# Phase-0 layer norm fed from pre-transposed x rows, with moments broadcast through DRAM, in place of PE transposes for chunks 2 to 7

A Trainium2 kernel in raw Bass, reviewed for correctness before it was run.

## The reference

~~~python
import numpy as np
import jax
import jax.numpy as jnp
def _softmax(x, axis=-1):
    return jax.nn.softmax(x, axis=axis)
def _gelu(x):
    return jax.nn.gelu(x, approximate=True)
def _silu(x):
    return jax.nn.silu(x)
def _sigmoid(x):
    return jax.nn.sigmoid(x)
def _layernorm(x, axis=-1, eps=1e-05):
    m = jnp.mean(x, axis=axis, keepdims=True)
    v = jnp.var(x, axis=axis, keepdims=True)
    return (x - m) / jnp.sqrt(v + eps)
def _scatter_add(tgt, idx, src, axis=0):
    return tgt.at[idx].add(src)
def _segment_sum(src, seg, n):
    return jax.ops.segment_sum(src, seg, n)
kernel_name = 'mk_macaron_d1_jaxref_r8_b32a26'
def setup_inputs(seed: int=0):
    np.random.seed(seed)
    _w = jnp.asarray
    def _L0_attn_setup():
        import jax, jax.numpy as jnp
        import numpy as np
        D_MODEL = 256
        N_HEADS = 16
        HEAD_DIM = D_MODEL // N_HEADS
        ROPE_THETA = 10000.0
        BATCH = 2
        SEQ_LEN = 256
        def _apply_rope(x):
            S = x.shape[2]
            inv_freq = 1.0 / ROPE_THETA ** (jnp.arange(0, HEAD_DIM, 2, dtype=jnp.float32) / HEAD_DIM)
            t = jnp.arange(S, dtype=jnp.float32)
            freqs = jnp.outer(t, inv_freq)
            cos = jnp.cos(freqs)
            sin = jnp.sin(freqs)
            x1 = x[..., 0::2]
            x2 = x[..., 1::2]
            rot = jnp.stack([x1 * cos - x2 * sin, x1 * sin + x2 * cos], axis=-1)
            return rot.reshape(x.shape)
        key = jax.random.key(seed)
        ks = jax.random.split(key, 5)
        scale = 1.0 / np.sqrt(D_MODEL)
        x = jax.random.normal(ks[0], (BATCH, SEQ_LEN, D_MODEL), dtype=jnp.float32)
        Wq = jax.random.normal(ks[1], (D_MODEL, D_MODEL), dtype=jnp.float32) * scale
        Wk = jax.random.normal(ks[2], (D_MODEL, D_MODEL), dtype=jnp.float32) * scale
        Wv = jax.random.normal(ks[3], (D_MODEL, D_MODEL), dtype=jnp.float32) * scale
        Wo = jax.random.normal(ks[4], (D_MODEL, D_MODEL), dtype=jnp.float32) * scale
        return {'x': x, 'Wq': Wq, 'Wk': Wk, 'Wv': Wv, 'Wo': Wo}
    _L0_attn_in = _L0_attn_setup()
    def _L0_ffn_setup():
        import jax, jax.numpy as jnp
        import numpy as np
        EPS = 1e-08
        def _bit_quant(w):
            scale = jnp.maximum(jnp.mean(jnp.abs(w)), EPS)
            w_ternary = jnp.clip(jnp.round(w / scale), -1.0, 1.0)
            return w + jax.lax.stop_gradient(w_ternary - w)
        key = jax.random.key(seed)
        k = jax.random.split(key, 5)
        emb, dff = (256, 1024)
        B, S = (4, 256)
        x = jax.random.normal(k[0], (B, S, emb), dtype=jnp.float32)
        w1 = jax.random.normal(k[1], (dff, emb), dtype=jnp.float32) * 0.02
        b1 = jax.random.normal(k[2], (dff,), dtype=jnp.float32) * 0.02
        w2 = jax.random.normal(k[3], (emb, dff), dtype=jnp.float32) * 0.02
        b2 = jax.random.normal(k[4], (emb,), dtype=jnp.float32) * 0.02
        return {'x': x, 'w1': w1, 'b1': b1, 'w2': w2, 'b2': b2}
    _L0_ffn_in = _L0_ffn_setup()
    _d = {'L0_attn_x': _L0_attn_in['x'], 'L0_attn_Wq': _L0_attn_in['Wq'], 'L0_attn_Wk': _L0_attn_in['Wk'], 'L0_attn_Wv': _L0_attn_in['Wv'], 'L0_attn_Wo': _L0_attn_in['Wo'], 'L0_ffn_w1': _L0_ffn_in['w1'], 'L0_ffn_b1': _L0_ffn_in['b1'], 'L0_ffn_w2': _L0_ffn_in['w2'], 'L0_ffn_b2': _L0_ffn_in['b2']}
    _x0 = _d['L0_attn_x']
    _d['L0_attn_x'] = jax.random.normal(jax.random.fold_in(jax.random.key(seed), 1), (16, 256, 256), dtype=_x0.dtype)
    del _x0
    return _d
def reference(L0_attn_x, L0_attn_Wq, L0_attn_Wk, L0_attn_Wv, L0_attn_Wo, L0_ffn_w1, L0_ffn_b1, L0_ffn_w2, L0_ffn_b2):
    def _L0_attn_ref(x, Wq, Wk, Wv, Wo):
        import jax, jax.numpy as jnp
        import numpy as np
        D_MODEL = 256
        N_HEADS = 16
        HEAD_DIM = D_MODEL // N_HEADS
        ROPE_THETA = 10000.0
        BATCH = 2
        SEQ_LEN = 256
        def _apply_rope(x):
            S = x.shape[2]
            inv_freq = 1.0 / ROPE_THETA ** (jnp.arange(0, HEAD_DIM, 2, dtype=jnp.float32) / HEAD_DIM)
            t = jnp.arange(S, dtype=jnp.float32)
            freqs = jnp.outer(t, inv_freq)
            cos = jnp.cos(freqs)
            sin = jnp.sin(freqs)
            x1 = x[..., 0::2]
            x2 = x[..., 1::2]
            rot = jnp.stack([x1 * cos - x2 * sin, x1 * sin + x2 * cos], axis=-1)
            return rot.reshape(x.shape)
        B, S, _ = x.shape
        q = (x @ Wq.T).reshape(B, S, N_HEADS, HEAD_DIM).transpose(0, 2, 1, 3)
        k = (x @ Wk.T).reshape(B, S, N_HEADS, HEAD_DIM).transpose(0, 2, 1, 3)
        v = (x @ Wv.T).reshape(B, S, N_HEADS, HEAD_DIM).transpose(0, 2, 1, 3)
        q = _apply_rope(q)
        k = _apply_rope(k)
        scores = jnp.einsum('bhqd,bhkd->bhqk', q, k) / np.sqrt(HEAD_DIM).astype(np.float32)
        causal = jnp.tril(jnp.ones((S, S), dtype=bool))
        scores = jnp.where(causal, scores, -jnp.inf)
        attn = jax.nn.softmax(scores, axis=-1)
        out = jnp.einsum('bhqk,bhkd->bhqd', attn, v)
        out = out.transpose(0, 2, 1, 3).reshape(B, S, N_HEADS * HEAD_DIM)
        return out @ Wo.T
    def _L0_ffn_ref(x, w1, b1, w2, b2):
        import jax, jax.numpy as jnp
        import numpy as np
        EPS = 1e-08
        def _bit_quant(w):
            scale = jnp.maximum(jnp.mean(jnp.abs(w)), EPS)
            w_ternary = jnp.clip(jnp.round(w / scale), -1.0, 1.0)
            return w + jax.lax.stop_gradient(w_ternary - w)
        w1q = _bit_quant(w1)
        w2q = _bit_quant(w2)
        h = jnp.einsum('bsd,fd->bsf', x, w1q) + b1
        h = jax.nn.gelu(h, approximate=False)
        return jnp.einsum('bsf,df->bsd', h, w2q) + b2
    x = L0_attn_x
    x = x + 0.5 * _L0_ffn_ref(_layernorm(x, axis=-1), L0_ffn_w1, L0_ffn_b1, L0_ffn_w2, L0_ffn_b2)
    x = x + _L0_attn_ref(_layernorm(x, axis=-1), L0_attn_Wq, L0_attn_Wk, L0_attn_Wv, L0_attn_Wo)
    x = x + 0.5 * _L0_ffn_ref(_layernorm(x, axis=-1), L0_ffn_w1, L0_ffn_b1, L0_ffn_w2, L0_ffn_b2)
    return x
_drawn_inputs = setup_inputs
def setup_inputs(seed=0):
    import zlib
    import numpy as np
    out = dict(_drawn_inputs(seed))
    spreads = {}
    factors = {'L0_attn_Wq': 8.0,
     'L0_attn_Wk': 8.0,
     'L0_attn_Wv': 8.0,
     'L0_attn_Wo': 8.0,
     'L0_ffn_b1': 8.0,
     'L0_ffn_b2': 200.0}
    for name, (base, spread) in spreads.items():
        noise = np.random.default_rng([zlib.crc32(name.encode()), seed]).standard_normal(out[name].shape)
        drawn = base * np.exp(spread * noise) if base else spread * noise
        out[name] = jnp.asarray(drawn.astype(out[name].dtype))
    for name, factor in factors.items():
        out[name] = (out[name] * factor).astype(out[name].dtype)
    return out
~~~

## The kernel before

This version passed the check below.

Parts that the change does not touch are left out, as marked.

~~~python
import concourse.bass as bass
from concourse import mybir
from collections import namedtuple
from contextlib import ExitStack
import numpy as np
F32 = mybir.dt.float32
F32R = mybir.dt.float32r
BF16 = mybir.dt.bfloat16
ALU = mybir.AluOpType
ACT = mybir.ActivationFunctionType
AX = mybir.AxisListType
P = 128
BATCH, SEQ, D, F, HEADS = 16, 256, 256, 1024, 16
HD = D // HEADS
KC = D // P
FC = F // P
AHEAD, BEGUN = 7, 4
TILES = BATCH * SEQ // P
CT = 4
CHUNKS = TILES // CT
LAST = CHUNKS - 1
CN = CT * P
QT = SEQ // P
GROUPS = HEADS // 4
BY_ACT = (0, 2, 4, 7)
BY_DVE = (1, 3, 5, 6)
MORE_BY_ACT = FC - len(BY_ACT)
LN_EPS = 1e-5
QUANT_EPS = 1e-8
MASKED = -1e30
PARTS = 3
SLOTS = 6
HALF_ARRAY = 64
HALVES = P // HALF_ARRAY
FENCE = SEQ // HALF_ARRAY - 1
SPLIT = SLOTS * HD
SCORED = FENCE + SPLIT
ROWS = SCORED + PARTS
def macaron_kernel(nc, x, w1t, b1, w2t, b2, wqk, wv, wo, rope_cos, rope_sin, out):
    ctx = ExitStack()
    with ctx:
        def sb(name, shape, dt=F32):
            return ctx.enter_context(nc.sbuf_tensor(name, shape, dt))
        def bank(name):
            return ctx.enter_context(nc.psum_tensor(name, [P, 512], F32))
        def sem(name):
            return ctx.enter_context(nc.semaphore(name))
        banks = [bank(f"bank{i}") for i in range(8)]
        scratch = nc.dram_tensor("qk_slots", (BATCH, 2, SLOTS, 2, HD // 2, HEADS, SEQ), BF16, kind="Internal").ap()
        rden_dram = nc.dram_tensor("rden_slots", (BATCH, 2, 4 * KC * SEQ), F32, kind="Internal").ap()
        heads_dram = nc.dram_tensor("head_slots", (BATCH, 2, 4, 2 * HD, KC * SEQ), F32, kind="Internal").ap()
        res = sb("res", [P, TILES, D])
        w1q = sb("w1q", [P, KC, F], F32R)
        w2q = sb("w2q", [P, FC, D], F32R)
        b1c = sb("b1c", [P, FC])
        b2h = sb("b2h", [P, D])
        wqk_hi, wqk_lo = sb("wqk_hi", [P, KC, 2 * D], F32R), sb("wqk_lo", [P, KC, 2 * D], F32R)
        wv_hi, wv_lo = sb("wv_hi", [P, KC, D], F32R), sb("wv_lo", [P, KC, D], F32R)
# ... lines 59 to 63 left out
        mask_qk = sb("mask_qk", [P, P], BF16)
        mask_kq = sb("mask_kq", [P, P], BF16)
        ones_mean = sb("ones_mean", [P, P])
        att_t = [sb(f"att_t{n}", [P, KC, SEQ], F32R) for n in ("_hi", "_lo")]
        pad_cols = sb("pad_cols", [P, HD])
        stats = sb("stats", [P, CT, 6])
        both = sb("both", [P, CT, 2])
        apart = sb("apart", [P, CT])
        variance = sb("variance", [P, CT])
        mean = sb("mean", [P, CT])
        minus_half = sb("minus_half", [P, CT])
        rstd = sb("rstd", [P, CT])
        shift = sb("shift", [P, CT])
        xn = sb("xn", [P, CT, D])
        xt_hi, xt_lo = sb("xt_hi", [P, KC, CN], F32R), sb("xt_lo", [P, KC, CN], F32R)
        wsum = sb("wsum", [P, 32])
        wsum2 = sb("wsum2", [P, 4])
        wtot = sb("wtot", [P, 2])
        thr = sb("thr", [P, 2, 2])
        w1_in, w2_in = [sem(f"w1_in{k}") for k in range(KC)], sem("w2_in")
        bias_in, attw_in, x_in = sem("bias_in"), sem("attw_in"), sem("x_in")
        const_ready, b2_ready = sem("const_ready"), sem("b2_ready")
        attw_hi, attw_lo = sem("attw_hi"), sem("attw_lo")
        s_fold, s_fold2, s_tot, s_mean, s_thr, s_low1, s_low, s_quant = (sem(n) for n in (
            "w1_fold", "w2_fold", "w_tot", "w_mean", "w_thr", "w1_low", "w2_low", "w_quant"))
        ln_stat, ln_mom, ln_rstd, xn_ready = (sem(n) for n in (
            "ln_stat", "ln_mom", "ln_rstd", "xn_ready"))
        x0_shift = sem("x0_shift")
        xt_ps, xt_hi_s, xt_lo_s = sem("xt_ps"), sem("xt_hi_s"), sem("xt_lo_s")
        h_ready, g_ready, ghi_s, ghi_act, glo_s = sem("h_ready"), sem("g_ready"), sem("ghi_s"), sem("ghi_act"), sem("glo_s")
        y_ready, y_done, xb_ready = sem("y_ready"), sem("y_done"), sem("xb_ready")
        out_s, wo_done = sem("out_s"), sem("att_wo_done")
        by_cos, by_sin, rot, rest = (sb(n, [P, 2, 2 * SEQ]) for n in ("by_cos", "by_sin", "rot", "rest"))
        few = by_cos[0:PARTS, 0, :].bitcast(BF16)
        fence_q, fence_k, minus_rows = (few[:, i * SEQ:(i + 1) * SEQ] for i in range(3))
        rows_in = [sem(f"att_rows_in{p}") for p in range(2)]
        parts = [sb("parts0", [P, 2, PARTS, 2 * SEQ], BF16)]
        den, rden = (sb(n, [P, 2, KC * SEQ * 4 // P]) for n in ("den", "rden"))
# ... lines 102 to 105 left out
        def normaliser(pool, step, done, n, tiles):
            t = slice(0, tiles)
            mean_e, mean_o = stats[:, t, 1], stats[:, t, 4]
            pool.tensor_tensor(both[:, t, :], stats[:, t, 1:3], stats[:, t, 4:6], ALU.add).then_inc(step, 1)
            pool.tensor_tensor(apart[:, t], mean_e, mean_o, ALU.subtract).then_inc(step, 1)
            pool.wait_ge(step, 5 * n + 2)
            pool.tensor_tensor(apart[:, t], apart[:, t], apart[:, t], ALU.mult).then_inc(step, 1)
            pool.tensor_scalar(variance[:, t], both[:, t, 1], 4.0 / D, 4.0 * LN_EPS, ALU.mult, ALU.add).then_inc(step, 1)
            pool.tensor_scalar(mean[:, t], both[:, t, 0], 0.5, None, ALU.mult)
            pool.wait_ge(step, 5 * n + 4)
            pool.tensor_tensor(variance[:, t], variance[:, t], apart[:, t], ALU.add).then_inc(step, 1)
            pool.wait_ge(step, 5 * n + 5)
            pool.tensor_tensor(rstd[:, t], variance[:, t], minus_half[:, t], ALU.pow).then_inc(done, 1)
            pool.wait_ge(done, 2 * n + 1)
            pool.tensor_tensor(rstd[:, t], rstd[:, t], rstd[:, t], ALU.add).then_inc(done, 1)
        def moments(pool, n):
            pool.wait_ge(ln_stat, CT * n + CT)
# ... lines 123 to 126 left out
        def ln_apply(dve, c, n):
            dve.wait_ge(ln_rstd, 2 * n + 2)
            for t in range(CT):
                nc.vector.tensor_scalar(xn[:, t, :], res[:, CT * c + t, :], mean[:, t:t + 1], rstd[:, t:t + 1],
                                        ALU.subtract, ALU.mult).then_inc(xn_ready, 1)
        def transpose_x(pe, n):
            pe.wait_ge(xn_ready, CT * n + CT)
            pe.wait_ge(xt_lo_s, KC * n)
            for k in range(KC):
                for t in range(CT):
                    last = nc.tensor.transpose(banks[k][:, t * P:(t + 1) * P], xn[:, t, k * P:(k + 1) * P], ident[:])
                last.then_inc(xt_ps, 1)
        def round_xt(act, n, hi=xt_hi):
            for k in range(KC):
                act.wait_ge(xt_ps, KC * n + k + 1)
                nc.scalar.copy(hi[:, k, :], banks[k][:]).then_inc(xt_hi_s, 1)
        def split_xt(dve, n, hi=xt_hi, lo=xt_lo):
            for k in range(KC):
                dve.wait_ge(xt_hi_s, KC * n + k + 1)
                nc.vector.tensor_tensor(lo[:, k, :], banks[k][:], hi[:, k, :].bitcast(F32), ALU.subtract)\
                  .then_inc(xt_lo_s, 1)
        def hidden(c, f, to, x=(xt_hi, xt_lo)):
            for i, (k, part) in enumerate((k, part) for part in x for k in range(KC)):
                last = nc.tensor.matmul(to[:], w1q[:, k, f * P:(f + 1) * P], part[:, k, :], start=i == 0, stop=i == 2 * KC - 1)
            last.then_inc(h_ready, 1)
        def hidden_ahead(pe, f):
            if f == 0:
                pe.wait_ge(xt_hi_s, KC * (CHUNKS + 2))
                pe.wait_ge(xt_lo_s, KC * (CHUNKS + 2))
            if f > 4:
                pe.wait_ge(g_ready, 4 + FC * CHUNKS + f - 4)
            hidden(CHUNKS, f, banks[f % 5])
        def staging_free(sp):
# ... lines 160 to 182 left out
        def feed_forward(phase):
# ... lines 184 to 187 left out
            with ExitStack() as stack:
                def sb(name, shape, dt=F32):
                    return stack.enter_context(nc.sbuf_tensor(name, shape, dt))
                if phase == 0:
                    g, g_hi, g_lo = sb("g0", [P, FC, CN]), sb("g_hi0", [P, FC, CN], F32R), sb("g_lo0", [P, FC, CN], F32R)
                    last_hi, last_lo = (sb(n, [P, KC, CN], F32R) for n in ("xt_last_hi", "xt_last_lo"))
                    w1f, w2f = sb("w1f", [P, KC, F]), sb("w2f", [P, FC, D])
                    wqk_f, wv_f, wo_f = sb("wqk_f", [P, KC, 2 * D]), sb("wv_f", [P, KC, D]), sb("wo_f", [P, KC, D])
                    b2f = sb("b2f", [P, D])
                    raw = [w1f[:].rearrange("p c f -> p (c f)"), w2f[:].rearrange("p c f -> p (c f)")]
                    tern = [w1q[:].rearrange("p c f -> p (c f)"), w2q[:].rearrange("p c f -> p (c f)")]
                    att_weights = ((wqk_hi, wqk_lo, wqk_f, wqk), (wv_hi, wv_lo, wv_f, wv), (wo_hi, wo_lo, wo_f, wo))
                else:
                    g_lo = sb("g_lo1", [P, FC, CN], F32R)
                    sb("not_used1", [P, 10 * F // 4 - 64, 4])
                    g, g_hi = sb("g1", [P, FC, CN]), sb("g_hi1", [P, FC, CN], F32R)
                def gelu(act, gc, f, of):
                    act.wait_ge(h_ready, FC * gc + f + 1)
                    nc.scalar.activation(g[:, f, :], of[:], ACT.Gelu, bias=b1c[:, f:f + 1]).then_inc(g_ready, 1)
                def cast_by_act(act, gc, f):
                    act.wait_ge(g_ready, 4 + FC * gc + f + 1)
                    nc.scalar.copy(g_hi[:, f, :], g[:, f, :]).then_inc(ghi_act, 1)
                def cast_by_dve(dve, gc, f):
                    dve.wait_ge(g_ready, 4 + FC * gc + f + 1)
                    nc.vector.tensor_copy(g_hi[:, f, :], g[:, f, :]).then_inc(ghi_s, 1)
                def low_part(dve, gc, f, first=False):
                    if first:
                        dve.wait_ge(ghi_act, f + 1)
# ... lines 216 to 222 left out
                def threshold(m):
                    nc.vector.wait_ge(s_mean, m + 1)
                    nc.vector.tensor_scalar(thr[:, m, 0:1], y_bank[m][:, 0:1], QUANT_EPS, 0.5, ALU.max, ALU.mult).then_inc(s_thr, 1)
                    nc.vector.wait_ge(s_thr, 2 * m + 1)
                    nc.vector.tensor_scalar(thr[:, m, 1:2], thr[:, m, 0:1], -1.0, None, ALU.mult).then_inc(s_thr, 1)
                def sync(sp):
                    if phase == 0:
# ... lines 230 to 233 left out
                        for k in range(2):
                            sp.dma_start(w1f[:, k, :], w1t[k * P:(k + 1) * P, :]).then_inc(w1_in[k], 16)
                        for k in range(KC):
                            sp.wait_ge(w1_in[k], 16)
# ... lines 238 to 240 left out
                        load_x(1)
                        for _, _, full, src in att_weights:
                            sp.dma_start(full[:], src.rearrange("(c p) f -> p c f", p=P)).then_inc(attw_in, 16)
                        sp.dma_start(cos_t[:], rope_cos).then_inc(attw_in, 16)
                        sp.dma_start(sin_t[:], rope_sin).then_inc(attw_in, 16)
                        with sp.Fori(2, CHUNKS) as c:
                            sp.wait_ge(x_in, 16 * c)
                            load_x(c)
                        sp.wait_ge(attw_in, 80)
                    else:
                        with sp.Fori(0, LAST) as c:
                            sp.wait_ge(y_done, CT * (base + c) + CT + 2)
                            sp.dma_start(out[bass.ts(c, CN), :].rearrange("(t p) d -> p t d", p=P), res[:, bass.ts(c, CT), :])\
                              .then_inc(out_s, 16)
                        for t in range(CT * LAST, CT * CHUNKS):
                            sp.wait_ge(y_done, CT * base + t + 1 + 2)
                            sp.dma_start(out[t * P:(t + 1) * P, :], res[:, t, :]).then_inc(out_s, 16)
                        sp.wait_ge(out_s, 16 * (LAST + CT))
                def gpsimd(pool):
                    if phase == 0:
                        constants(pool)
                        moments(pool, 0)
                        pool.tensor_scalar(shift[:], both[:, :, 0], -0.5, None, ALU.mult).then_inc(x0_shift, 1)
                        pool.wait_ge(x0_shift, 1)
                        pool.wait_ge(ln_rstd, 2)
                        pool.tensor_tensor(shift[:], shift[:], rstd[:], ALU.mult).then_inc(x0_shift, 1)
                        pool.wait_ge(bias_in, 32)
                        pool.tensor_scalar(b2h[:], b2f[:], 0.5, None, ALU.mult).then_inc(b2_ready, 1)
                        pool.wait_ge(b2_ready, 1)
                        pool.wait_ge(s_quant, 1)
                    def residual(c):
                        pool.wait_ge(xn_ready, CT * (norm + c) + CT)
                        pool.tensor_tensor(res[:, bass.ts(c, CT), :], res[:, bass.ts(c, CT), :],
                                           b2h[:].unsqueeze(1).broadcast_to([P, CT, D]), ALU.add).then_inc(xb_ready, 1)
                    residual(0)
                    if phase == 0:
                        moments(pool, 1)
                        residual(1)
                        for n, (hi, lo, full, _) in enumerate(att_weights):
                            pool.wait_ge(attw_hi, n + 1)
                            pool.tensor_tensor(lo[:], full[:], hi[:].bitcast(F32), ALU.subtract).then_inc(attw_lo, 1)
                        pool.wait_ge(attw_lo, len(att_weights))
                    with pool.Fori(2 - phase, CHUNKS) as c:
                        moments(pool, c + norm)
                        residual(c)
                    if phase == 0:
                        moments(pool, CHUNKS)
                        for t in range(2):
                            pool.wait_ge(turning.rope_s, t + 1)
                            pool.tensor_tensor(rot[:, t, :], by_cos[:, t, :], by_sin[:, t, :], ALU.add).then_inc(turning.rot_s, 1)
                        for t in range(2):
                            pool.wait_ge(turning.mid_s, t + 1)
                            pool.tensor_tensor(parts[0][:, t, 2, :], rest[:, t, :], parts[0][:, t, 1, :], ALU.subtract)\
                                .then_inc(turning.low_s, 1)
                def vector(dve, of_last=None):
                    if phase == 0:
# ... lines 297 to 306 left out
                        for half in range(2):
                            f = slice(half * F // 2, (half + 1) * F // 2)
                            if half == 0:
                                dve.wait_ge(s_thr, 2)
                            nc.vector.tensor_scalar(w1q[:, :, f], w1f[:, :, f], thr[:, 0, 1:2], None, ALU.is_lt).then_inc(s_low1, 1)
                            dve.wait_ge(s_low1, half + 1)
                            nc.vector.scalar_tensor_tensor(w1q[:, :, f], w1f[:, :, f], thr[:, 0, 0:1], w1q[:, :, f].bitcast(F32),
                                                           ALU.is_gt, ALU.subtract).then_inc(s_quant, 1)
                            if half == 0:
                                split_xt(dve, 0)
# ... lines 317 to 319 left out
                    def ternary_w2(k):
                        piece = slice(k * 512, (k + 1) * 512)
                        if k == 0:
                            dve.wait_ge(s_thr, 4)
                        nc.vector.tensor_scalar(tern[1][:, piece], raw[1][:, piece], thr[:, 1, 1:2], None, ALU.is_lt).then_inc(s_low, 1)
                        dve.wait_ge(s_low, k + 1)
                        nc.vector.scalar_tensor_tensor(tern[1][:, piece], raw[1][:, piece], thr[:, 1, 0:1],
# ... lines 327 to 334 left out
                        for t in range(2):
                            dve.wait_ge(turning.top_s, t + 1)
                            nc.vector.tensor_tensor(rest[:, t, :], rot[:, t, :], parts[0][:, t, 0, :], ALU.subtract)\
                                .then_inc(turning.rest_s, 1)
                    def chunk(c, following, ahead, begun=0):
                        gc, n = c + base, c + norm + 1
                        first = phase == 0 and isinstance(c, int) and c == 0
                        closing = phase == 0 and isinstance(c, int) and c == LAST
                        before = phase == 0 and isinstance(c, int) and c == LAST - 1
                        late = phase == 1 and isinstance(c, int) and c < 3
                        y = y_bank + h_bank if closing else y_bank + y_bank
                        if closing:
                            ln_apply(dve, following, n)
                        for f in range(FC):
                            if first and f < 2:
                                ternary_w2(f)
                            if closing and f == FC // 2 + 1:
                                split_xt(dve, n)
                            if f in BY_DVE and not first and f >= begun:
# ... lines 354 to 356 left out
                                    ternary_w2(f)
                                low_part(dve, gc, f - 1, first)
                            if late and c == 0 and f == FC - 3:
                                of_last.reciprocals(dve)
                        if late:
                            of_last.normed_heads(dve, c)
                        low_part(dve, gc, FC - 1, first)
                        if closing:
                            turn_first()
                        elif following is not None:
                            ln_apply(dve, following, n)
                        dve.wait_ge(xb_ready, gc + 1)
                        if late:
                            of_last.low_att(dve, c)
                        for t in range(CT):
                            if t == 2 and following is not None and not closing:
                                if before:
                                    split_xt(dve, n, last_hi, last_lo)
                                else:
                                    split_xt(dve, n)
                                if ahead is not None:
                                    if phase == 0 and not before:
                                        dve.wait_ge(x_in, 16 * c + 48)
                                    ln_stats(ahead)
                                if late:
                                    of_last.add_output(dve, c)
                            dve.wait_ge(y_ready, CT * gc + t + 1)
                            nc.vector.scalar_tensor_tensor(res[:, CT * c + t, :], y[t][:, 0:D], 0.5,
                                                           res[:, CT * c + t, :], ALU.mult, ALU.add).then_inc(y_done, 1)
                    if phase == 0:
                        dve.wait_ge(x_in, 32)
# ... lines 388 to 393 left out
                    else:
# ... lines 395 to 400 left out
                        chunk(LAST, None, None)
                    dve.wait_ge(y_done, CT * (base + CHUNKS) + 2)
                def scalar(act, of_last=None):
                    if phase == 0:
                        act.preload_act_table(ACT.Gelu)
                        act.sem_inc(g_ready, 4)
                        with nc.allow_non_contiguous_dma(reason="b1 is 4 KiB in all"):
                            act.dma_start(b1c[:], b1.rearrange("(c p) -> p c", p=P)).then_inc(bias_in, 16)
                        act.dma_start(b2f[:], b2.partition_broadcast(P)).then_inc(bias_in, 16)
                    def chunk(c, more, to=xt_hi, begun=0):
                        gc = c + base
# ... lines 412 to 422 left out
                        if closing:
                            for t in range(2):
                                act.wait_ge(turning.rot_s, t + 1)
                                nc.scalar.copy(parts[0][:, t, 0, :], rot[:, t, :]).then_inc(turning.top_s, 1)
                            for t in range(2):
                                act.wait_ge(turning.rest_s, t + 1)
                                nc.scalar.copy(parts[0][:, t, 1, :], rest[:, t, :]).then_inc(turning.mid_s, 1)
                        elif more:
                            if phase == 1 and isinstance(c, int) and c < 3:
                                of_last.copy_att(act, c)
                            round_xt(act, c + norm + 1, to)
                    if phase == 0:
                        act.wait_ge(x0_shift, 2)
                        for t in range(CT):
                            nc.scalar.activation(xn[:, t, :], res[:, t, :], ACT.Identity, bias=shift[:, t:t + 1],
                                                 scale=rstd[:, t:t + 1]).then_inc(xn_ready, 1)
                        round_xt(act, 0)
                        act.wait_ge(w2_in, 32)
                        for k in range(4):
                            nc.scalar.activation(g[:, k, :], raw[1][:, k * 512:(k + 1) * 512], ACT.Abs,
# ... lines 443 to 445 left out
                    if phase == 0:
                        chunk(0, True)
                        act.wait_ge(attw_in, 80)
                        for hi, _, full, _ in att_weights:
                            nc.scalar.copy(hi[:], full[:]).then_inc(attw_hi, 1)
                        with act.Fori(1, LAST - 1) as c:
                            chunk(c, True)
# ... lines 453 to 460 left out
                def tensor(pe, of_last=None):
# ... lines 462 to 465 left out
                    def first_qk(n):
                        pe.wait_ge(xt_hi_s, KC * n + KC)
                        pe.wait_ge(xt_lo_s, KC * n + KC)
                        for t in range(2):
                            qk_products(nc, banks[t], t, (wqk_hi, wqk_lo), [part[:, :, 0:SEQ] for part in (xt_hi, xt_lo)])\
                                .then_inc(turning.qk_ready, 1)
                    def chunk(c, more):
# ... lines 473 to 477 left out
                        closing = phase == 0 and isinstance(c, int) and c == LAST
                        pe.wait_ge(xt_hi_s, KC * n + KC)
                        pe.wait_ge(xt_lo_s, KC * n + KC)
                        for f in range(FC):
                            if closing and f == FC // 2:
# ... lines 483 to 489 left out
                            if phase == 1 and not opening and f == 3:
                                pe.wait_ge(wo_done, BATCH - 2 + c if isinstance(c, int) and c < 3 else BATCH + 1)
                            if opening:
                                pe.wait_ge(g_ready, 4 + FC * gc + f - 4)
# ... lines 494 to 507 left out
                        pe.wait_ge(y_done, CT * gc + 2)
                        if opening:
                            pe.wait_ge(wo_done, BATCH - 2)
                        for f in range(FC):
                            if first:
                                pe.wait_ge(s_quant, 3 + f // 2)
                            pe.wait_ge(glo_s, FC * gc + f + 1)
                            for t in range(2):
                                second(t, f)
                        if more and not closing:
                            transpose_x(pe, n + 1)
                        if phase == 1 and isinstance(c, int) and c < 3:
                            of_last.output(pe, c)
                        for t in range(2, CT):
                            if closing:
                                pe.wait_ge(g_ready, 4 + FC * gc + FC // 2 + t - 1)
                            else:
                                pe.wait_ge(y_done, CT * gc + t + 1)
                            for f in range(FC):
# ... lines 527 to 573 left out
Q_RUNS = ((0, 0, 2), (2, 0, 3), (5, 0, 1))
K_RUNS = ((0, 0, 3), (3, 0, 1), (4, 0, 2))
STORES = 16 * len(Q_RUNS)
LOADS = 16 * 2
UNITS = 3 * GROUPS
HALF = HEADS // 2
FIRST, LOOPED, AFTER = -2, (4, 3), 17
PASSES = tuple((w, a, k) for w, a in ((0, 0), (0, 1), (1, 0)) for k in range(KC))
class Period:
    def __init__(self, p, par=None, pairs=None):
        self.p, self.known = p, pairs is None
        self.par = p % 2 if self.known else par
# ... lines 586 to 608 left out
Turning = namedtuple("Turning", "scratch by_cos by_sin rot rest parts qk_ready rope_s rot_s top_s rest_s mid_s low_s stored")
def qk_products(nc, to, t, w, x):
    for e in range(2):
        for n, (i, a, k) in enumerate(PASSES):
# ... lines 613 to 627 left out
def attention(nc, sem, banks, turning, res, wqk, wv, wo, cos_t, sin_t, ident, ident_b, mask_qk, mask_kq, att_t, o_sb, att, rden_rows, den, rden, rden_dram, heads_dram, rows_in, minus_rows,
# ... lines 629 to 642 left out
    with ExitStack() as ctx:
        def sb(name, shape, dt=F32):
            return ctx.enter_context(nc.sbuf_tensor(name, shape, dt))
# ... lines 646 to 656 left out
        def constant_rows(queue, par):
            queue.dma_start(k6[par][SCORED:ROWS, :, :], minus_rows.unsqueeze(1).broadcast_to([PARTS, HEADS, SEQ]))\
                 .then_inc(rows_in[par], 16)
            for buf, rows in ((q6, fence_q), (k6, fence_k)):
                queue.dma_start(buf[par][0:FENCE, :, :], rows.unsqueeze(1).broadcast_to([FENCE, HEADS, SEQ])).then_inc(rows_in[par], 16)
        def reciprocals(dve, p):
            dve.wait_ge(den_in, 32 * p.p)
# ... lines 664 to 666 left out
        def normed_heads(dve, p):
            dve.wait_ge(heads_in, 16 * (p.p - 2))
            dve.wait_ge(rden_in, 16 * (p.p - 2))
            nc.vector.tensor_tensor(att[:], att[:], rden_rows[:], ALU.mult).then_inc(normed, 1)
        def copy_att(act, p):
            act.wait_ge(normed, p.p - 2)
            nc.scalar.copy(att_t[0][:].rearrange("p k s -> p (k s)"), att[:]).then_inc(att_hi_s, 1)
        def low_att(dve, p):
            dve.wait_ge(att_hi_s, p.p - 2)
            nc.vector.tensor_tensor(att_t[1][:].rearrange("p k s -> p (k s)"), att[:],
                                    att_t[0][:].rearrange("p k s -> p (k s)").bitcast(F32), ALU.subtract).then_inc(att_lo_s, 1)
        def output(pe, p, to=mixed[1]):
            pe.wait_ge(att_lo_s, p.p - 2)
            if to is o_bank:
# ... lines 681 to 695 left out
        def sync(sp):
# ... lines 697 to 722 left out
            def load_output(p):
# ... lines 724 to 728 left out
                sp.dma_start(rden_rows[:], rden_dram[b].rearrange("h (j s) -> h j s", j=4).unsqueeze(2)
                             .broadcast_to([2, 4, HD, KC * SEQ])).then_inc(rden_in, 16)
            def step(p, h):
                if h == 0 and p.has(-2):
# ... lines 733 to 753 left out
        def gpsimd(pool):
# ... lines 755 to 761 left out
            def split_max(p, h):
# ... lines 763 to 767 left out
                pool.wait_ge(max_s, 4 * n + 1)
                pool.tensor_tensor(max_rest[:], mx[:, h, :, :], m_parts[:, :, 0, :], ALU.subtract).then_inc(max_s, 1)
                pool.wait_ge(max_s, 4 * n + 2)
                pool.tensor_tensor(m_parts[:, :, 1, :], max_rest[:], zero[:], ALU.add).then_inc(max_s, 1)
                pool.wait_ge(max_s, 4 * n + 3)
                pool.tensor_tensor(m_parts[:, :, 2, :], max_rest[:], m_parts[:, :, 1, :], ALU.subtract).then_inc(max_s, 1)
            def rotate(p, t):
                b = p.p + 3
# ... lines 776 to 912 left out
        def scalar(act, then):
            def copy_heads(p, h):
                act.wait_ge(pv_done, 2 * p.p + h)
                if p.has(-1):
                    act.wait_ge(o_stored, 16 * (2 * p.p + h - 1))
                nc.scalar.copy(o_sb[:], o_bank[:]).then_inc(o_copied, 1)
            def store_heads(p, h):
                act.wait_ge(o_copied, 2 * p.p + h)
# ... lines 921 to 931 left out
            def top(p, t):
                b, par = p.p + 3, p.parity(3)
                act.wait_ge(rot_s, 2 * b + t + 1)
                if p.has(1):
                    act.wait_ge(stored[par][t], STORES * p.turn(3))
                nc.scalar.copy(parts[par][:, t, 0, :], rot[:, t, :]).then_inc(top_s, 1)
            def middle(p, t):
                b, par = p.p + 3, p.parity(3)
                act.wait_ge(rest_s, 2 * b + t + 1)
                nc.scalar.copy(parts[par][:, t, 1, :], rest[:, t, :]).then_inc(mid_s, 1)
            def copy_v(p, of=o_bank):
                b = p.p + 3
                act.wait_ge(v_ready, b + 1)
                nc.scalar.copy(v_all[:, bass.ts(b, QT), :].rearrange("p t d -> p (t d)"), of[:]).then_inc(v_done, 1)
            def copy_xt(p):
                act.wait_ge(xt_ps, p.p + 3)
                nc.scalar.copy(xt[p.parity(4)][0], mixed[0][:].rearrange("p (k n) -> p k n", k=KC)).then_inc(xt_hi_s, 1)
            def copy_max(p, h):
                act.wait_ge(mt_ps, 2 * (p.p + 1) + h + 1)
                if p.has(-1):
                    act.wait_ge(m_loaded[p.parity(1)][h], 16 * p.turn(1))
                if p.has(0):
                    act.wait_ge(m_loaded[p.parity(0)][h], 16 * (p.turn(0) + 1))
                nc.scalar.copy(mt[h][:], mt_bank[0:PARTS * HALF, 0:SEQ // 2].bitcast(BF16)).then_inc(mt_sb, 1)
            def step(p, h):
                last = p.known and p.p == BATCH
# ... lines 958 to 991 left out
        def tensor(pe):
            def fence(to, mask):
                for c in range(HALVES):
                    c = bass.ts(c, HALF_ARRAY)
                    nc.tensor.matmul(to[c, :, c], ident_b[:, c], mask[:, c].unsqueeze(1).broadcast_to([P, to.shape[1], HALF_ARRAY]), start=True, stop=False, skip_group_check=True)
            def halves(to, weights, moving, stop):
                for c in range(HALVES):
                    c = bass.ts(c, HALF_ARRAY)
                    last = nc.tensor.matmul(to[c, :], weights[:, c], moving, start=False, stop=stop, skip_group_check=True)
                return last
            def S(p, n):
                b, par, g, u = p.p + 1, p.parity(1), n // 3, n % 3
                if n == 0 and not p.has(-1):
                    pe.wait_ge(rows_in[par], 48)
                    pe.wait_ge(y_done, CT * CHUNKS + 2)
                if n % 6 == 0:
                    pe.wait_ge(loaded[par][n // 6], LOADS * (p.turn(1) + 1))
# ... lines 1009 to 1069 left out
            def QK(p):
                b, par = p.p + 3, p.parity(3)
                for t in range(2):
                    if t == 0 and p.has(3, 2):
                        pe.wait_ge(xt_lo_s, b - 1)
                    if t == 1 and p.has(-4):
                        pe.wait_ge(wo_done, p.p - 2)
                    elif t == 1 and p.has(2, 1):
                        pe.wait_ge(rope_s, 2 * b)
                    qk_products(nc, mixed[t], t, wqk, xt[par]).then_inc(qk_ready, 1)
            def V(p, to=o_bank):
                b, par = p.p + 3, p.parity(3)
                if p.has(0):
# ... lines 1083 to 1092 left out
            def XT(p):
# ... lines 1094 to 1096 left out
                for k in range(KC):
                    for t in range(QT):
                        last = nc.tensor.transpose(mixed[0][:, k * SEQ + t * P:k * SEQ + (t + 1) * P],
                                                   xn[:, QT * par + t, k * P:(k + 1) * P], ident[:])
                last.then_inc(xt_ps, 1)
            def step(p, h):
                closing = p.known and p.p == BATCH - 1
# ... lines 1104 to 1111 left out
                if h == 0:
# ... lines 1113 to 1119 left out
                    if p.known and p.p == FIRST:
                        V(Period(FIRST - 1), t_ring[1])
                        pe.wait_ge(y_done, CT * CHUNKS)
                    if p.has(3):
                        QK(p)
# ... lines 1125 to 1150 left out
def kernel(**inputs):
    import concourse.bacc as bacc
    from concourse.bass_utils import run_bass_kernel_spmd
    nc = bacc.Bacc("TRN2", target_bir_lowering=False, num_devices=1)
    freq = (1.0 / np.float32(10000.0) ** (np.arange(0, HD, 2, dtype=np.float32) / np.float32(HD))).astype(np.float32)
    angle = np.outer(np.arange(SEQ, dtype=np.float32), freq).astype(np.float32)
    cos, sin = np.cos(angle), np.sin(angle)
    def by_row(w):
        return np.asarray(w).T.reshape(D, HEADS, HD // 2, 2).transpose(0, 3, 2, 1).reshape(D, D)
    arrays = {
        "x": inputs["L0_attn_x"].reshape(BATCH * SEQ, D),
        "w1t": inputs["L0_ffn_w1"].T,
        "b1": inputs["L0_ffn_b1"],
        "w2t": inputs["L0_ffn_w2"].T,
        "b2": inputs["L0_ffn_b2"],
        "wqk": np.concatenate([by_row(inputs["L0_attn_Wq"]), by_row(inputs["L0_attn_Wk"])], axis=1),
        "wv": inputs["L0_attn_Wv"].T,
        "wo": inputs["L0_attn_Wo"].T.reshape(2, 2, 4, HD, D).transpose(1, 0, 2, 3, 4).reshape(D, D),
        "rope_cos": np.repeat(cos.T, HEADS, axis=0),
        "rope_sin": np.repeat(np.stack([-sin.T, sin.T], axis=1), HEADS, axis=0),
    }
    arrays = {n: np.ascontiguousarray(a) for n, a in arrays.items()}
    args = [nc.dram_tensor(n, a.shape, mybir.dt.from_np(a.dtype), kind="ExternalInput").ap() for n, a in arrays.items()]
    out = nc.dram_tensor("out", (BATCH * SEQ, D), F32, kind="ExternalOutput").ap()
# ... lines 1175 to 1178 left out
~~~

## The change

The change takes the TensorE transposes of the normalised input out of the first feed-forward's steady state. For chunks 2 to 7, SP loads x already transposed into `xn`, writes each chunk's mean and rstd to DRAM, and reads them back broadcast over all partitions. GpSimd then centres and scales the rows in place. ScalarE and VectorE split them into high and low float32r parts straight from SBUF, which frees PE time, PSUM banks and the `ln_apply` pass on VectorE.

~~~diff
--- before.py
+++ after.py
@@ -24,8 +24,10 @@
 GROUPS = HEADS // 4
 BY_ACT = (0, 2, 4, 7)
 BY_DVE = (1, 3, 5, 6)
 MORE_BY_ACT = FC - len(BY_ACT)
+TURNED = 2
+SKIPPED = CHUNKS - TURNED
 LN_EPS = 1e-5
 QUANT_EPS = 1e-8
 MASKED = -1e30
 PARTS = 3
@@ -35,9 +37,9 @@
 FENCE = SEQ // HALF_ARRAY - 1
 SPLIT = SLOTS * HD
 SCORED = FENCE + SPLIT
 ROWS = SCORED + PARTS
-def macaron_kernel(nc, x, w1t, b1, w2t, b2, wqk, wv, wo, rope_cos, rope_sin, out):
+def macaron_kernel(nc, x, xt_rows, w1t, b1, w2t, b2, wqk, wv, wo, rope_cos, rope_sin, out):
     ctx = ExitStack()
     with ctx:
         def sb(name, shape, dt=F32):
             return ctx.enter_context(nc.sbuf_tensor(name, shape, dt))
@@ -45,8 +47,9 @@
             return ctx.enter_context(nc.psum_tensor(name, [P, 512], F32))
         def sem(name):
             return ctx.enter_context(nc.semaphore(name))
         banks = [bank(f"bank{i}") for i in range(8)]
+        moments_dram = nc.dram_tensor("moment_rows", (CHUNKS, 2, CN), F32, kind="Internal").ap()
         scratch = nc.dram_tensor("qk_slots", (BATCH, 2, SLOTS, 2, HD // 2, HEADS, SEQ), BF16, kind="Internal").ap()
         rden_dram = nc.dram_tensor("rden_slots", (BATCH, 2, 4 * KC * SEQ), F32, kind="Internal").ap()
         heads_dram = nc.dram_tensor("head_slots", (BATCH, 2, 4, 2 * HD, KC * SEQ), F32, kind="Internal").ap()
         res = sb("res", [P, TILES, D])
@@ -69,11 +72,11 @@
         stats = sb("stats", [P, CT, 6])
         both = sb("both", [P, CT, 2])
         apart = sb("apart", [P, CT])
         variance = sb("variance", [P, CT])
-        mean = sb("mean", [P, CT])
+        moment = sb("moment", [P, 2, CT])
+        mean, rstd = moment[:, 0, :], moment[:, 1, :]
         minus_half = sb("minus_half", [P, CT])
-        rstd = sb("rstd", [P, CT])
         shift = sb("shift", [P, CT])
         xn = sb("xn", [P, CT, D])
         xt_hi, xt_lo = sb("xt_hi", [P, KC, CN], F32R), sb("xt_lo", [P, KC, CN], F32R)
         wsum = sb("wsum", [P, 32])
@@ -88,8 +91,9 @@
             "w1_fold", "w2_fold", "w_tot", "w_mean", "w_thr", "w1_low", "w2_low", "w_quant"))
         ln_stat, ln_mom, ln_rstd, xn_ready = (sem(n) for n in (
             "ln_stat", "ln_mom", "ln_rstd", "xn_ready"))
         x0_shift = sem("x0_shift")
+        xt_in, moments_out, moments_in, centred = (sem(n) for n in ("xt_in", "moments_out", "moments_in", "xt_centred"))
         xt_ps, xt_hi_s, xt_lo_s = sem("xt_ps"), sem("xt_hi_s"), sem("xt_lo_s")
         h_ready, g_ready, ghi_s, ghi_act, glo_s = sem("h_ready"), sem("g_ready"), sem("ghi_s"), sem("ghi_act"), sem("glo_s")
         y_ready, y_done, xb_ready = sem("y_ready"), sem("y_done"), sem("xb_ready")
         out_s, wo_done = sem("out_s"), sem("att_wo_done")
@@ -137,10 +141,27 @@
                     last = nc.tensor.transpose(banks[k][:, t * P:(t + 1) * P], xn[:, t, k * P:(k + 1) * P], ident[:])
                 last.then_inc(xt_ps, 1)
         def round_xt(act, n, hi=xt_hi):
             for k in range(KC):
-                act.wait_ge(xt_ps, KC * n + k + 1)
+                act.wait_ge(xt_ps, KC * (n if isinstance(n, int) and n < TURNED else n - SKIPPED) + k + 1)
                 nc.scalar.copy(hi[:, k, :], banks[k][:]).then_inc(xt_hi_s, 1)
+        xn_rows = xn[:].rearrange("p t d -> p (t d)").rearrange("p (k s) -> p k s", k=KC)
+        def round_rows(act, n, hi=xt_hi):
+            act.wait_ge(xn_ready, CT * n + CT)
+            for k in range(KC):
+                nc.scalar.copy(hi[:, k, :], xn_rows[:, k, :]).then_inc(xt_hi_s, 1)
+        def split_rows(dve, n, hi=xt_hi, lo=xt_lo):
+            for k in range(KC):
+                dve.wait_ge(xt_hi_s, KC * n + k + 1)
+                nc.vector.tensor_tensor(lo[:, k, :], xn_rows[:, k, :], hi[:, k, :].bitcast(F32), ALU.subtract).then_inc(xt_lo_s, 1)
+        def centre_rows(pool, c, moments_b):
+            pool.wait_ge(xt_in, 16 * (c - TURNED + 1))
+            pool.wait_ge(moments_in, 16 * (c - TURNED + 1))
+            for i, op in enumerate((ALU.subtract, ALU.mult)):
+                if i:
+                    pool.wait_ge(centred, c - TURNED + 1)
+                pool.tensor_tensor(xn_rows, xn_rows, moments_b[:, i, :].unsqueeze(1).broadcast_to([P, KC, CN]), op)\
+                    .then_inc(xn_ready if i else centred, CT if i else 1)
         def split_xt(dve, n, hi=xt_hi, lo=xt_lo):
             for k in range(KC):
                 dve.wait_ge(xt_hi_s, KC * n + k + 1)
                 nc.vector.tensor_tensor(lo[:, k, :], banks[k][:], hi[:, k, :].bitcast(F32), ALU.subtract)\
@@ -193,8 +214,9 @@
                     last_hi, last_lo = (sb(n, [P, KC, CN], F32R) for n in ("xt_last_hi", "xt_last_lo"))
                     w1f, w2f = sb("w1f", [P, KC, F]), sb("w2f", [P, FC, D])
                     wqk_f, wv_f, wo_f = sb("wqk_f", [P, KC, 2 * D]), sb("wv_f", [P, KC, D]), sb("wo_f", [P, KC, D])
                     b2f = sb("b2f", [P, D])
+                    moments_b = sb("moments_b", [P, 2, CN])
                     raw = [w1f[:].rearrange("p c f -> p (c f)"), w2f[:].rearrange("p c f -> p (c f)")]
                     tern = [w1q[:].rearrange("p c f -> p (c f)"), w2q[:].rearrange("p c f -> p (c f)")]
                     att_weights = ((wqk_hi, wqk_lo, wqk_f, wqk), (wv_hi, wv_lo, wv_f, wv), (wo_hi, wo_lo, wo_f, wo))
                 else:
@@ -246,8 +268,18 @@
                         with sp.Fori(2, CHUNKS) as c:
                             sp.wait_ge(x_in, 16 * c)
                             load_x(c)
                         sp.wait_ge(attw_in, 80)
+                        for c in range(TURNED, CHUNKS):
+                            sp.wait_ge(xt_lo_s, KC * c)
+                            sp.dma_start(xn_rows, xt_rows[c]).then_inc(xt_in, 16)
+                            sp.wait_ge(ln_rstd, 2 * c + 2)
+                            with nc.allow_non_contiguous_dma(reason="4 KiB in all"):
+                                for a in range(2):
+                                    sp.dma_start(moments_dram[c, a].rearrange("(t p) -> p t", p=P), moment[:, a, :])\
+                                      .then_inc(moments_out, 16)
+                            sp.wait_ge(moments_out, 32 * (c - TURNED + 1))
+                            sp.dma_start(moments_b[:], moments_dram[c].partition_broadcast(P)).then_inc(moments_in, 16)
                     else:
                         with sp.Fori(0, LAST) as c:
                             sp.wait_ge(y_done, CT * (base + c) + CT + 2)
                             sp.dma_start(out[bass.ts(c, CN), :].rearrange("(t p) d -> p t d", p=P), res[:, bass.ts(c, CT), :])\
@@ -268,9 +300,10 @@
                         pool.tensor_scalar(b2h[:], b2f[:], 0.5, None, ALU.mult).then_inc(b2_ready, 1)
                         pool.wait_ge(b2_ready, 1)
                         pool.wait_ge(s_quant, 1)
                     def residual(c):
-                        pool.wait_ge(xn_ready, CT * (norm + c) + CT)
+                        if phase == 1 or isinstance(c, int):
+                            pool.wait_ge(xn_ready, CT * (norm + c) + CT)
                         pool.tensor_tensor(res[:, bass.ts(c, CT), :], res[:, bass.ts(c, CT), :],
                                            b2h[:].unsqueeze(1).broadcast_to([P, CT, D]), ALU.add).then_inc(xb_ready, 1)
                     residual(0)
                     if phase == 0:
@@ -282,8 +315,10 @@
                         pool.wait_ge(attw_lo, len(att_weights))
                     with pool.Fori(2 - phase, CHUNKS) as c:
                         moments(pool, c + norm)
                         residual(c)
+                        if phase == 0:
+                            centre_rows(pool, c, moments_b)
                     if phase == 0:
                         moments(pool, CHUNKS)
                         for t in range(2):
                             pool.wait_ge(turning.rope_s, t + 1)
@@ -340,8 +375,9 @@
                         gc, n = c + base, c + norm + 1
                         first = phase == 0 and isinstance(c, int) and c == 0
                         closing = phase == 0 and isinstance(c, int) and c == LAST
                         before = phase == 0 and isinstance(c, int) and c == LAST - 1
+                        by_rows = phase == 0 and not first and not closing
                         late = phase == 1 and isinstance(c, int) and c < 3
                         y = y_bank + h_bank if closing else y_bank + y_bank
                         if closing:
                             ln_apply(dve, following, n)
@@ -362,17 +398,19 @@
                             of_last.normed_heads(dve, c)
                         low_part(dve, gc, FC - 1, first)
                         if closing:
                             turn_first()
-                        elif following is not None:
+                        elif following is not None and not by_rows:
                             ln_apply(dve, following, n)
                         dve.wait_ge(xb_ready, gc + 1)
                         if late:
                             of_last.low_att(dve, c)
                         for t in range(CT):
                             if t == 2 and following is not None and not closing:
                                 if before:
-                                    split_xt(dve, n, last_hi, last_lo)
+                                    split_rows(dve, n, last_hi, last_lo)
+                                elif by_rows:
+                                    split_rows(dve, n)
                                 else:
                                     split_xt(dve, n)
                                 if ahead is not None:
                                     if phase == 0 and not before:
@@ -429,9 +467,12 @@
                                 nc.scalar.copy(parts[0][:, t, 1, :], rest[:, t, :]).then_inc(turning.mid_s, 1)
                         elif more:
                             if phase == 1 and isinstance(c, int) and c < 3:
                                 of_last.copy_att(act, c)
-                            round_xt(act, c + norm + 1, to)
+                            if phase == 0 and not first:
+                                round_rows(act, c + norm + 1, to)
+                            else:
+                                round_xt(act, c + norm + 1, to)
                     if phase == 0:
                         act.wait_ge(x0_shift, 2)
                         for t in range(CT):
                             nc.scalar.activation(xn[:, t, :], res[:, t, :], ACT.Identity, bias=shift[:, t:t + 1],
@@ -513,9 +554,9 @@
                                 pe.wait_ge(s_quant, 3 + f // 2)
                             pe.wait_ge(glo_s, FC * gc + f + 1)
                             for t in range(2):
                                 second(t, f)
-                        if more and not closing:
+                        if more and not closing and (phase == 1 or first):
                             transpose_x(pe, n + 1)
                         if phase == 1 and isinstance(c, int) and c < 3:
                             of_last.output(pe, c)
                         for t in range(2, CT):
@@ -1158,8 +1199,9 @@
     def by_row(w):
         return np.asarray(w).T.reshape(D, HEADS, HD // 2, 2).transpose(0, 3, 2, 1).reshape(D, D)
     arrays = {
         "x": inputs["L0_attn_x"].reshape(BATCH * SEQ, D),
+        "xt_rows": inputs["L0_attn_x"].reshape(CHUNKS, CN, KC, P).transpose(0, 3, 2, 1),
         "w1t": inputs["L0_ffn_w1"].T,
         "b1": inputs["L0_ffn_b1"],
         "w2t": inputs["L0_ffn_w2"].T,
         "b2": inputs["L0_ffn_b2"],
~~~

## The check

The check is the build for the chip, then a run in the instruction-level simulator with its race detector on. The run must end, and the outputs must be finite and agree with the reference within bounds. The ways it can end:

A. it passes
B. a data race: two accesses to the same memory (SBUF, PSUM or DRAM) that nothing orders, a PSUM bank conflict among them
C. a semaphore race: a wait that different increments can meet, or an increment or clear that is not ordered with a wait and can change what the wait sees
D. deadlock or hang: instructions wait on each other for ever, whether the build finds the cycle, the simulator stops, or the run times out
E. NaN or inf turns up in an output or on the way
F. wrong values: finite, but they differ from the reference by more than the check allows
G. a read of memory that was never written or still holds another tile's data, or an access out of bounds
H. the build refuses the kernel: no space, an operand or instruction that the hardware rules do not allow, or a check of the builder such as low-precision accumulation
I. the chip stops the program with an error

## The review, before the run

Constants: CHUNKS=8, CT=4, KC=2, FC=8, TURNED=2, SKIPPED=6.

**Layout.** `xt_rows` is (8, 128, 2, 512), so feature = k*128+p and column = token in chunk. `moments_dram[c, a].rearrange("(t p) -> p t")` gives the same token order. Subtract then mult uses row 0 = mean and row 1 = rstd. Safe.

**`xt_ps`.** PE now transposes n=0, 1, 8, 9 and so on. n=8 waits for KC*(8-6)+k+1 = 5, 6 after four earlier increments. n=9 waits for 7, 8. Consistent.

**`xn_ready`.** ACT gives 4 for n=0, DVE 4 for n=1, Pool CT at once for n=2..7, DVE again for n=8. Each group is ordered behind the previous one. An increment of 4 on a compute instruction is unusual and carries a small build risk.

**`xn` reuse.** SP waits `xt_lo_s >= KC*c` before loading chunk c. That follows split n=c-1, which follows the ACT copy and Pool's writes, or PE's reads for n=1. The closing `ln_apply` follows `split_rows` of n=7 through its wait for `ln_rstd`, which Pool raises only after the `ln_stats(ahead)` that VectorE issues behind that split. Safe.

**`xt_hi`/`xt_lo`.** `round_rows` no longer waits on PE. ACT has already passed `h_ready` for f=7 of the running chunk, assuming the left-out loop runs gelu for every f. PE is therefore done with both operands.

**`stats` and `moment`.** `ln_apply`'s wait on `ln_rstd` is gone. `split_rows` depends on `xn_ready`, which follows Pool's moments, so `ln_stats(ahead)` stays ordered. Pool rewrites `moment` only after `moments_in`, which SP issues after `moments_out`. Safe.

**`residual`.** Only the statistics read res chunk c now, and `moments` waits for them. Keeping the `xn_ready` wait would have deadlocked, and it is removed in the loop.

**Progress.** Chunk c's split of n=c+1 needs only statistics and `xt_lo_s` from chunk c-1. No cycle found.

**Space.** The phase-0 stack is 87,040 bytes per partition. Phase 1's is 16,384+39,936+32,768 = 89,088. It fits if phase 1 did.

**Least trusted: the slot of `moments_b`.** It belongs to phase 0's ExitStack, after `b2f`, at about 82,944..87,040 from the stack base. Attention reuses this memory.

SP's last phase-0 action for c=7 is `sp.dma_start(moments_b[:], ...).then_inc(moments_in, 16)`, and SP does not wait for it. Pool then reads `moments_b` twice in `centre_rows`. SP runs on into attention.

There `constant_rows` writes `k6` and `q6`, four buffers of 16*256*2 = 8,192 bytes, 32,768 in all. Its source `few` lies in `by_cos`, which the closing chunk's turn overwrites. The writes must therefore be issued before that turn, and only SP reaches attention code so early.

At that time g, g_hi and g_lo (0..49,152) are live, as are `last_hi` and `last_lo` (to 57,344). The raw-weight staging up to 82,944 is only 25,600 bytes. Buffers placed over it must run past its end, onto `moments_b`.

The guard is `staging_free(sp)`, unchanged. By its name it waits for the weight staging (quantisation, `attw_lo`), which is satisfied long before c=7. Such waits would order neither the last `moments_in` DMA nor Pool's reads against the row DMAs on partitions 0..2 and 99..101. DMAs issued from one queue are not ordered, as the Trainium skill's "DMA: Bandwidth & Descriptors" page states.

Attention writes by the other engines are ordered, because each has passed the n=7 chain.

Two things could save it. `staging_free` may wait for the last chunk's `h_ready`, or the buffers may lie elsewhere. Both are in left-out lines, and the change adds no wait after the SP loop.

Chances: A 0.39, B 0.43, C 0.03, D 0.04, E 0.01, F 0.03, G 0.01, H 0.05, I 0.01.

Forecast: B

## The result

The version failed with a data race.

~~~text
RaceCondition: Single-core race (core 0)
WRITE(k6_1) without proper synchronization with prior op WRITE(moments_b) that updates moments_in to 96, but this WRITE only waited on moments_in >= 80. Both are SDMA packets (numbered per (queue, engine) ring, over the whole run, in the order their producers registered them): prior is packets on HWDGE queue of SP (qSPDynamicHW) engines 0,1,2,3,4,5,6,7,8,9,10,11,12,13,14,15 (#40 on engine 0); current is packets on HWDGE queue of SP (qSPDynamicHW) engines 0,1,2 (#44 on engine 0): the two DMAs spray these bytes over their engines differently (or the simulator does not know which engine moves whi [cut]
Prior Instruction I-132 :  SP DMACopy wait:S[moments_out]>=192 out=[dt.float32@moments_b_set:[[1024, 128], [1, 1024]]] in=[dt.float32@moment_rows_set+7168:[[0, 128], [1, 1024]]] queue=qSPDynamicHW mode=Copy oob_is_err=True cce_op=AluOpType.bypass single_packet=False ant_dge_precooked=True  update:S[moments_in]+=16
Current Instruction I-139 :  SP DMACopy out=[dt.bfloat16@k6_1_set+405504:[[4096, 3], [256, 16], [1, 256]]] in=[dt.bfloat16@by_cos_set+512:[[2048, 3], [0, 16], [1, 256]]] queue=qSPDynamicHW mode=Copy oob_is_err=True cce_op=AluOpType.bypass single_packet=False ant_dge_precooked=False  update:S[att_rows_in1]+=16
~~~

## The repair

A later version passed the same check. Against the failing version:

~~~diff
--- before.py
+++ after.py
@@ -273,18 +273,19 @@
                             sp.wait_ge(xt_lo_s, KC * c)
                             sp.dma_start(xn_rows, xt_rows[c]).then_inc(xt_in, 16)
                             sp.wait_ge(ln_rstd, 2 * c + 2)
                             with nc.allow_non_contiguous_dma(reason="4 KiB in all"):
                                 for a in range(2):
                                     sp.dma_start(moments_dram[c, a].rearrange("(t p) -> p t", p=P), moment[:, a, :])\
                                       .then_inc(moments_out, 16)
                             sp.wait_ge(moments_out, 32 * (c - TURNED + 1))
                             sp.dma_start(moments_b[:], moments_dram[c].partition_broadcast(P)).then_inc(moments_in, 16)
+                        sp.wait_ge(xn_ready, CT * CHUNKS)
                     else:
                         with sp.Fori(0, LAST) as c:
                             sp.wait_ge(y_done, CT * (base + c) + CT + 2)
                             sp.dma_start(out[bass.ts(c, CN), :].rearrange("(t p) d -> p t d", p=P), res[:, bass.ts(c, CT), :])\
                               .then_inc(out_s, 16)
                         for t in range(CT * LAST, CT * CHUNKS):
                             sp.wait_ge(y_done, CT * base + t + 1 + 2)
                             sp.dma_start(out[t * P:(t + 1) * P, :], res[:, t, :]).then_inc(out_s, 16)
                         sp.wait_ge(out_s, 16 * (LAST + CT))
~~~

## Why

**The fault.** `moments_b` is new in phase 0's ExitStack (`moments_b = sb("moments_b", [P, 2, CN])`), and attention reuses that memory after phase 0. The last DMA into it is issued by SP and then left in flight:

`sp.dma_start(moments_b[:], moments_dram[c].partition_broadcast(P)).then_inc(moments_in, 16)`

In the failing version nothing follows it in SP's phase-0 program, so SP goes on to its attention work with no printed wait for that DMA. The reported write there is the first DMA of `constant_rows` with `par` = 1, into `k6[par][SCORED:ROWS, :, :]`.

**Reading the message.**
- The prior write waits for `moments_out` >= 192. The code waits for `32 * (c - TURNED + 1)`, so c = 7. The source offset 7168 is 7 rows of 2 x 512 elements, which agrees. It raises `moments_in` to 16 x 6 = 96.
- The current write starts at element 405504 of `k6_1`. A partition holds 16 x 256 = 4096 elements, so this is partition 99, which is SCORED = 3 + 96. It covers partitions 99 to 101. Its source offset 512 in `by_cos` is `minus_rows`.
- SP never waits on `moments_in` itself, so the "80" is inherited. At c = 7 SP waits for `xt_lo_s` >= 14, which needs the split of n = 6. That split follows `round_rows`, which follows Pool's `centre_rows` for c = 6. Pool waited there for `moments_in` >= 16 x 5 = 80. SP's wait for `ln_rstd` >= 16 carries the same 80, since Pool makes those moments after its trip c = 6. No wait that SP had passed stands for the sixth increment.

Both DMAs sit on SP's queue, but that does not order them. The message gives the earlier one engines 0 to 15 and the later one engines 0, 1 and 2.

**A second hazard on the same bytes.** Pool reads `moments_b` twice for c = 7, in the subtract and in the mult. Those reads start only once `moments_in` is 96, so they were unordered against the `k6` write as well. The run stopped on the write pair, and no message shows this one.

**The repair.** Its one line is `sp.wait_ge(xn_ready, CT * CHUNKS)`, after the loop on SP. The count is 32: eight normalised chunks, n = 0 to 7, at 4 each.
- The last 4 come from Pool's mult for c = 7, through `.then_inc(xn_ready if i else centred, CT if i else 1)`.
- The mult comes after the subtract (the wait on `centred`) and after `moments_in` >= 96.
- When 32 is reached, the DMA has landed and both Pool reads are finished. This puts real order between the uses and does not merely silence the check.
- The increments for n = 8 cannot stand in for them. They come from `ln_apply` in the closing chunk, behind DVE's split of n = 7.
- The wait adds no cycle through the new row path, since SP has by then issued every DMA that Pool's trip c = 7 needs.

Waiting for `moments_in` >= 96 instead would order the reported pair, but by reading it would leave Pool's reads open (not run).

The `xt_ps` renumbering with `SKIPPED`, the guarded wait in `residual`, the `xt_rows` layout, `by_rows` and the PE condition are unchanged by the repair and have no part in the fault.

**Not settled.** The message prints no addresses for the two tensors, so the extent of the overlap is not shown, nor whether a `q6` buffer also touches `moments_b`. The body of `staging_free` is left out. The run shows only that no wait SP had passed implied the sixth `moments_in`.

## On a chip

It could do harm on a chip: the Trainium skill's page "DMA: Bandwidth & Descriptors" says nothing orders DMAs across the 16 engines and that sharing a queue is no substitute for a completion wait. By the code, a late `moments_b` write would spoil constant rows of `k6`, or Pool would take `k6` constants for mean and rstd, in either case without an error. How often the timing would allow it is not shown.

## The review in hindsight

The review forecast B and named the actual pair: the c = 7 `moments_b` DMA against SP's `constant_rows` writes.

The deciding step was to follow one engine across the phase boundary: "SP's last phase-0 action for c=7 is `sp.dma_start(moments_b[:], ...).then_inc(moments_in, 16)`, and SP does not wait for it." The second step was the space count. The raw-weight staging offers 25,600 bytes, four row buffers need 32,768, and `moments_b` starts where the staging ends. The message confirms that `k6_1` overlaps `moments_b`, on partitions 99 to 101 as the review listed; it prints no addresses, so the placement itself stays inferred.

It also saw that Pool's reads were open, not only the DMA. The repair's choice of `xn_ready` covers those reads, where `moments_in` alone would not.

The overlap was inferred from sizes, and the review said so and kept A at 0.39. It could have gone one step further from the printed code. In the printed waits, SP's strongest knowledge of `moments_in` comes through `xt_lo_s` >= 14 and `ln_rstd` >= 16 at c = 7 and is worth 80 of 96. That is the number the tool printed, and it shows that none of the new loop's waits covers the last trip. No other flaw stands out.

## What to carry to other kernels

When a change adds a buffer to a scope whose memory a later phase reuses, check each engine that runs on into that phase: before it touches that memory it must be ordered behind the buffer's writers and its readers. In a loop where trip c is covered by a wait in trip c+1, the final trip has no such cover, so check that some wait after the loop supplies it. Two DMAs on one queue are not ordered by that queue when the earlier one writes the bytes that they share. A wait on the last consumer's completion covers both the DMA and the reads if that consumer itself waited for the DMA's full count and for the earlier reads, while a wait on the DMA alone leaves the reads open.
